# A change to a kernel

A Trainium2 kernel in raw Bass. Each change is traced through the code before it is run; then its result is given, and at the end why.

## The inputs

From the reference program:

~~~python
kernel_name = 'mk_early_fusion_d1_tok_img1024_r4_8daf4b'
~~~

The reference program's inputs, by name, type and shape:

~~~text
x: float32 [32, 3, 96, 96]
txt: float32 [32, 32, 256]
L0_tok_ln1_g: float32 [768]
L0_tok_ln1_b: float32 [768]
L0_tok_W_proj: float32 [768, 256]
L0_tok_b_proj: float32 [256]
L0_tok_ln2_g: float32 [256]
L0_tok_ln2_b: float32 [256]
L0_tok_cls_token: float32 [1, 1, 256]
L0_tok_pos_emb: float32 [1, 37, 256]
L0_attn_q_w: float32 [16, 64, 256]
L0_attn_q_b: float32 [16, 1, 64]
L0_attn_k_w: float32 [16, 64, 256]
L0_attn_k_b: float32 [16, 1, 64]
L0_attn_v_w: float32 [16, 64, 256]
L0_attn_v_b: float32 [16, 1, 64]
L0_attn_l_w: float32 [256, 1024]
L0_attn_l_b: float32 [1, 256]
L0_ffn_w_g: float32 [256, 8]
L0_ffn_c_fc: float32 [8, 256, 1024]
L0_ffn_c_proj: float32 [8, 1024, 256]
~~~

## The kernel

This version passes the check below. Parts that the changes do not touch are left out, as marked.

~~~python
from contextlib import ExitStack
import concourse.bass as bass
from concourse import mybir
F32 = mybir.dt.float32
F32R = mybir.dt.float32r
BF16 = mybir.dt.bfloat16
I32 = mybir.dt.int32
U32 = mybir.dt.uint32
ALU = mybir.AluOpType
ACT = mybir.ActivationFunctionType
AX = mybir.AxisListType.X
BATCH, SEQ, D = 32, 69, 256
NPATCH, NTXT, PD = 36, 32, 768
HEADS, HD = 16, 64
NEXP, FF, TOPK = 8, 1024, 2
# ... lines 16 to 20 left out
KD = D // 128
KP = PD // 128
KF = FF // 128
# ... lines 24 to 31 left out
GROUPS = BATCH // BPG
# ... lines 33 to 82 left out
class Step:
    def __init__(self, i, k=None, span=1):
        self.i, self.k, self.span = i, k, span
    def of(self, f):
        if self.k is None:
            return f(self.i)
        return self.k * (f(self.i + self.span) - f(self.i)) + f(self.i)
# ... lines 90 to 98 left out
def wait(eng, sem, step, f):
    assert step.k is None or f(step.i) >= 0
    if step.k is not None or f(step.i) > 0:
        eng.wait_ge(sem, step.of(f))
def wait_apart(eng, sem, step, f):
    wait(eng, sem, step, f)
    if step.k is not None:
# ... lines 106 to 137 left out
def program(nc, patches, txt, ln1_g, ln1_b, w_proj, b_proj, ln2_g, ln2_b, cls, pos,
# ... lines 139 to 142 left out
    with ctx:
        def sb(name, shape, dt=F32, stack=ctx):
            return stack.enter_context(nc.sbuf_tensor(name, shape, dt))
        def sem(name):
            return ctx.enter_context(nc.semaphore(name))
        pair = [ctx.enter_context(nc.psum_tensor(f"pair{i}", [128, 2, 512], F32)) for i in range(2)]
        lone = [ctx.enter_context(nc.psum_tensor(f"lone{i}", [128, 512], F32)) for i in range(2)]
        shared = [pair[1][:, 0, :], pair[1][:, 1, :], lone[1], lone[0]]
# ... lines 151 to 201 left out
        wl_hi = sb("wl_hi", [128, PAIRS, D], F32R, bmem)
# ... lines 203 to 229 left out
            a_mv = [sb(f"a_mv{i}", [128, 2], F32, amem) for i in range(4)]
            a_var = [sb(f"a_var{i}", [128, 1], F32, amem) for i in range(4)]
            stat_row = [sb(f"stat_row{i}", [2, 128], F32, amem) for i in range(2)]
            gain_bias = sb("gain_bias", [128, KP, 2], F32, amem)
            sums = sb("sums", [2, D], F32, amem)
            g1_sb = sb("g1_sb", [128, KP], F32, amem)
            b1_sb = sb("b1_sb", [128, KP], F32, amem)
            pT_hi = [pT_hi0, sb("pT_hi1", [128, KP, 128], F32R, amem)]
            pT_lo = [pT_lo0, sb("pT_lo1", [128, KP, 128], F32R, amem)]
            spin = sb("spin", [128, D], BF16, amem)
        flat0 = raw0[:, :]
        wq_raw = raw1[:, :].rearrange("p (k n) -> p k n", k=KD)
        wl_raw = flat0[:, 0:PAIRS * D].rearrange("p (k n) -> p k n", k=PAIRS)
        at = PAIRS * D
        wp_raw = flat0[:, at:at + KP * D].rearrange("p (k n) -> p k n", k=KP)
        at += KP * D
        patch = [flat0[:, at + i * PD:at + (i + 1) * PD] for i in range(3)] + [qkv[2 + i][:, :, :].rearrange("p c n -> p (c n)")[:, 0:PD] for i in range(2)]
        at += 2 * PD
        wp_hi = ctx0[0][:, :, :].rearrange("p c n -> p (c n)")[:, 0:KP * D].rearrange("p (k n) -> p k n", k=KP)
        wp_lo = ctx0[1][:, :, :].rearrange("p c n -> p (c n)")[:, 0:KP * D].rearrange("p (k n) -> p k n", k=KP)
        with ExitStack() as smem:
            expo = [sb(f"expo{i}", [SEQ, EACH, SEQ], F32, smem) for i in range(2)]
            vals = [sb(f"vals{i}", [SEQ, EACH, HD], F32, smem) for i in range(2)]
            top = sb("top", [SEQ, EACH], F32, smem)
            zsum = sb("zsum", [SEQ, EACH], F32, smem)
            zinv = sb("zinv", [SEQ, EACH], F32, smem)
            m_stat = sb("m_stat", [TR, TPG, 6], F32, smem)
            m_mv = sb("m_mv", [TR, TPG, 2], F32, smem)
            m_rs = sb("m_rs", [TR, TPG], F32, smem)
            xT_hi = [sb(f"xT_hi{i}", [128, KD, GT], F32R, smem) for i in range(2)]
            xT_lo = [sb(f"xT_lo{i}", [128, KD, GT], F32R, smem) for i in range(2)]
            x2T = raw1[:, KD * GT:2 * KD * GT].rearrange("p (k n) -> p k n", k=KD)
            xn = sb("xn", [TR, TPG, D], F32, smem)
            n_stat = sb("n_stat", [TR, TPG, 6], F32, smem)
            n_mv = sb("n_mv", [TR, TPG, 2], F32, smem)
            n_rs = sb("n_rs", [TR, TPG], F32, smem)
        bmem.close()
        with ExitStack() as cmem:
            raw_fc = sb("raw_fc", [128, KD, FF], F32, cmem)
            raw_pj = sb("raw_pj", [128, KF, D], F32, cmem)
            fc_hi = sb("fc_hi", [128, KD, FF], F32R, cmem)
            fc_lo = sb("fc_lo", [128, KD, FF], F32R, cmem)
            pj_hi = sb("pj_hi", [128, KF, D], F32R, cmem)
            pj_lo = sb("pj_lo", [128, KF, D], F32R, cmem)
            xe_hi = sb("xe_hi", [128, KD, CAP], F32R, cmem)
            xe_lo = sb("xe_lo", [128, KD, CAP], F32R, cmem)
            act_f = [sb(f"act_f{i}", [128, CAP], F32, cmem) for i in range(2)]
            act_hi = sb("act_hi", [128, KF, CAP], F32R, cmem)
            act_lo = sb("act_lo", [128, KF, CAP], F32R, cmem)
            yrow = [sb(f"yrow{i}", [XR, XT, D], F32, cmem) for i in range(2)]
        s_const, s_wp, s_gain, s_bp, s_small, s_wll, s_pos, s_ident, s_class, s_text = (
            sem(n) for n in ("s_const", "s_wp", "s_gain", "s_bp", "s_small", "s_wll", "s_pos", "s_ident", "s_class", "s_text"))
        s_texts = sem("s_texts")
        s_wql = [sem(f"s_wql{i}") for i in range(6)]
        s_patch = [sem(f"s_patch{i}") for i in range(PBUF)]
        s_rows = [sem(f"s_rows{i}") for i in range(4)]
        s_spin, s_zeros, s_half, s_masks, s_n_rs, s_m_rs = (
            sem(n) for n in ("s_spin", "s_zeros", "s_half", "s_masks", "s_n_rs", "s_m_rs"))
        s_a_ln, s_a_std, s_z_rs, s_turned, s_stat, s_pT, s_pT_hi, s_pT_lo, s_z, s_z1, s_z_ln, s_zmul, s_zrow = (
            sem(n) for n in ("s_a_ln", "s_a_std", "s_z_rs", "s_turned", "s_stat", "s_pT", "s_pT_hi", "s_pT_lo", "s_z", "s_z1", "s_z_ln",
                             "s_zmul", "s_zrow"))
        s_wp_hi, s_wp_lo, s_wq_hi, s_wq_lo, s_wq_lo2, s_wl_hi, s_wl_lo, s_gb, s_cs, s_sums = (
            sem(n) for n in ("s_wp_hi", "s_wp_lo", "s_wq_hi", "s_wq_lo", "s_wq_lo2", "s_wl_hi", "s_wl_lo", "s_gb", "s_cs", "s_sums"))
        s_full = [sem(f"s_full{i}") for i in range(BANKS)]
        s_free = [sem(f"s_free{i}") for i in range(BANKS)]
# ... lines 295 to 300 stand in the diff
                             "s_prob", "s_ids", "s_sent"))
        s_reach, s_in_row, s_spread, s_blank, s_parts = (
            sem(n) for n in ("s_reach", "s_in_row", "s_spread", "s_blank", "s_parts"))
        s_half_mid, s_half_gelu, s_half_hi, s_half_lo = (sem(n) for n in ("s_half_mid", "s_half_gelu", "s_half_hi", "s_half_lo"))
        s_part_of, s_wg_mid, s_last, s_denom, s_share = (sem(n) for n in ("s_part_of", "s_wg_mid", "s_last", "s_denom", "s_share"))
        s_fcl, s_pjl, s_fc_hi, s_fc_lo, s_pj_hi, s_pj_lo = (
            sem(n) for n in ("s_fcl", "s_pjl", "s_fc_hi", "s_fc_lo", "s_pj_hi", "s_pj_lo"))
        s_xg = [[sem(f"s_xg{i}_{h}") for h in range(2)] for i in range(2)]
        s_xe, s_xe_hi, s_xe_lo, s_mid, s_gelu, s_act_hi, s_act_lo, s_y, s_yrow, s_added = (
            sem(n) for n in ("s_xe", "s_xe_hi", "s_xe_lo", "s_mid", "s_gelu", "s_act_hi", "s_act_lo", "s_y", "s_yrow", "s_added"))
        y_banks = [lone[0], lone[1], pair[0][:, 0, :], pair[0][:, 1, :], lone[0], lone[1]]
        def use(kind, step, shift, c):
            bank = USE[(kind, step.i + shift, c)][0]
            return bank, lambda i: USE[(kind, i + shift, c)][1]
        def f32(ap):
            return ap.bitcast(F32)
        every = rows[:, :, :].rearrange("p (g t) d -> p t g d", t=TPG)
        block = ctx.enter_context(nc.Block())
        @block.sync
        def _(sp):
            def load_patch(i):
                sp.dma_start(patch[i], patches[i]).then_inc(s_patch[i], 16)
            def load_wq(n):
                w = slice(n * PIECE, (n + 1) * PIECE)
                sp.dma_start(wq_raw[:, :, w], w_qkv.rearrange("(k p) n -> p k n", p=128)[:, :, w]).then_inc(s_wql[n], 16)
            def move_rows(i):
                sp.wait_ge(s_zrow, i + 1)
                for n, m, t, r in PATCH_RUNS[i]:
                    sp.dma_start(rows[r:r + m, t, :], z_row[i % 4][n:n + m, :]).then_inc(s_rows[i % 4], 16)
            sp.dma_start(ident[:, :], ident_in).then_inc(s_ident, 16)
            load_patch(0)
            sp.dma_start(wp_raw, w_proj.rearrange("(k p) n -> p k n", p=128)).then_inc(s_wp, 16)
            sp.dma_start(g1_sb[:, :], ln1_g).then_inc(s_gain, 16)
            sp.dma_start(b1_sb[:, :], ln1_b).then_inc(s_gain, 16)
            load_patch(1)
            sp.wait_ge(s_zeros, 1)
            sp.dma_start(bp_sb[1:2, :], b_proj).then_inc(s_bp, 16)
            sp.dma_start(g2_sb[:, :], ln2_g.broadcast_to([128, D])).then_inc(s_small, 16)
            sp.dma_start(b2_sb[:, :], ln2_b.broadcast_to([128, D])).then_inc(s_small, 16)
            load_patch(2)
            load_wq(0)
            load_patch(3)
            load_wq(1)
            load_patch(4)
            load_wq(2)
            for b in range(BPG):
                t, r = divmod(b * SEQ, TR)
                sp.dma_start(every[r:r + 1, t, :, :], cls.unsqueeze(1).broadcast_to([1, GROUPS, D])).then_inc(s_class, 16)
            txt_seq = txt.rearrange("(g b) s d -> b s g d", b=BPG)
            def load_text(run, groups, done):
                b, n, r, t, m = run
                sp.dma_start(every[r:r + m, t, groups, :], txt_seq[b, n:n + m, groups, :]).then_inc(done, 16)
            load_wq(3)
            for run in TEXT_RUNS:
                load_text(run, slice(0, 1), s_text)
            load_wq(4)
            move_rows(0)
            load_wq(5)
            move_rows(1)
            load_text(TEXT_RUNS[0], slice(1, GROUPS), s_texts)
            load_text(TEXT_RUNS[1], slice(1, GROUPS), s_texts)
            move_rows(2)
            move_rows(3)
            move_rows(4)
            for run in TEXT_RUNS[2:]:
# ... lines 366 to 392 left out
            def stage_d(st):
                if st.i + 1 < NEXP:
                    nxt = st.of(lambda i: i + 1)
                    if st.i == 0 and st.k is None:
# ... lines 397 to 405 left out
        def _(pool):
# ... lines 407 to 438 left out
            def add_positions(st, shift):
                g = st.of(lambda i: i + shift)
                r = rows[:, g * TPG:(g + 1) * TPG, 0:D] if st.k is None else rows[:, bass.ds(g * TPG, TPG), 0:D]
# ... lines 442 to 463 left out
            for _, n, r, t, m in POS_RUNS:
# ... lines 465 to 491 left out
            def root_mid(st, shift):
# ... lines 493 to 496 left out
                t = slice(g * TPG, (g + 1) * TPG) if st.k is None else bass.ds(g * TPG, TPG)
# ... lines 498 to 512 left out
                                       prob[:, k, :].unsqueeze(2).broadcast_to([TR, TPG, NEXP]), ALU.mult).then_inc(s_prob, 1)
                before(5)
                pool.tensor_tensor(sent[:, :, D + 1:], part[:, 0, :, :], part[:, 1, :, :], ALU.add).then_inc(s_prob, 1)
            def store_x2(st, shift):
                wait(pool, s_prob, st, lambda i: 6 * (i + shift + 1))
                wait(pool, s_ids, st, lambda i: i + shift + 1)
                wait_apart(pool, s_x2, st, lambda i: i + shift + 1)
                g = st.of(lambda i: i + shift)
                pool.dma_start(x2_tile[:, bass.ds(g * TPG, TPG), :], sent[:, :, :]).then_inc(s_sent, 16)
            def spread(st, shift):
                def before(n):
                    wait(pool, s_spread, st, lambda i: SPREAD * (i + shift) + n)
                g = st.of(lambda i: i + shift)
                t = slice(g * TPG, (g + 1) * TPG) if st.k is None else bass.ds(g * TPG, TPG)
                wait(pool, s_reach, st, lambda i: i + shift + 1)
                pool.tensor_tensor(in_tile[:, :, :], reached[:, :, 0:XT], reached[:, :, 1:XT + 1], ALU.subtract)\
                    .then_inc(s_spread, 1)
                before(1)
                for n in range(PARTS):
                    pool.tensor_tensor(tile_id[:, :, n, :].rearrange("p (t k) s -> p t k s", k=TOPK),
                                       in_tile[:, :, :].rearrange("p (t k) s -> p t k s", k=TOPK),
                                       parts_of[:, t, n:n + 1].unsqueeze(3).broadcast_to([TR, TPG, TOPK, XT]), ALU.mult)\
                        .then_inc(s_spread, 1)
                before(3)
                if st.i + shift >= 1:
                    bank, nth = use("table", st, shift - 1, 0)
                    wait(pool, s_free[bank], st, nth)
                pool.tensor_tensor(in_spot[:, :, :, :],
                                   chosen[:, :, :, :].rearrange("p t k e -> p (t k) e").unsqueeze(3)
                                   .broadcast_to([TR, TPG * TOPK, NEXP, PARTS * XT]),
                                   tile_id[:, :, :, :].rearrange("p c n s -> p c (n s)").unsqueeze(2)
                                   .broadcast_to([TR, TPG * TOPK, NEXP, PARTS * XT]), ALU.mult).then_inc(s_spread, 1)
            def weigh_last():
                def before(n):
                    pool.wait_ge(s_prob, 6 * (GROUPS - 1) + n)
                pool.wait_ge(s_pick, PICKS * GROUPS)
                pool.tensor_tensor(gap[:, :], best[:, 1, :], best[:, 0, :], ALU.subtract).then_inc(s_share, 1)
                pool.wait_ge(s_share, 1)
                pool.tensor_tensor(gap[:, :], gap[:, :], m_rs[:, :], ALU.mult).then_inc(s_gap, 1)
                pool.wait_ge(s_egap, GROUPS)
                pool.tensor_tensor(denom[:, :], e_gap[:, :], minus1[0:TR, :], ALU.subtract).then_inc(s_denom, 1)
                pool.wait_ge(s_denom, 2)
                pool.tensor_tensor(prob[:, 1, :], prob[:, 0, :], e_gap[:, :], ALU.mult).then_inc(s_share, 1)
                pool.wait_ge(s_share, 2)
                for k in range(TOPK):
                    pool.tensor_tensor(part[:, k, :, :], chosen[:, :, k, :],
                                       prob[:, k, :].unsqueeze(2).broadcast_to([TR, TPG, NEXP]), ALU.mult).then_inc(s_prob, 1)
                before(2)
                pool.tensor_tensor(sent[:, :, D + 1:], part[:, 0, :, :], part[:, 1, :, :], ALU.add).then_inc(s_prob, 1)
            def stage_b(g):
                if g >= 2:
                    spread(Step(g), -2)
                if g + 1 < GROUPS:
                    root_in(Step(g), 1)
                if g == 0:
                    low_wq(5)
                    rows_here(PT - 1)
                if g + 2 < GROUPS:
                    add_positions(Step(g), 2)
                if g == 0:
                    pool.wait_ge(s_masks, 13)
                    pool.wait_ge(s_parts, 16)
                if g >= 1:
                    root_mid(Step(g), -1)
                    weigh(Step(g), -1)
# ... lines 578 to 589 stand in the diff
            def fetch(st, shift):
                p = (st.i + shift) % 2
                if st.k is not None or st.i + shift > 0:
                    pool.memset(xg[p][:, :, D:D + 1].bitcast(I32), FAR).then_inc(s_blank, 1)
                wait(pool, s_blank, st, lambda i: i + shift + 1)
                wait_apart(pool, s_found_ix, st, lambda i: i + shift + 1)
                for t, n in enumerate(SIZES):
# ... lines 597 to 602 stand in the diff
            def stage_d(st):
                p = st.i % 2
                wait_apart(pool, s_added, st, lambda i: 16 * XT * i)
                if st.i == 0:
                    pool.wait_ge(s_h2_out, 16 * GROUPS)
                if st.i + 1 < NEXP:
                    fetch(st, 1)
                for t, n in enumerate(SIZES):
                    wait_apart(pool, s_yrow, st, lambda i: XT * i + t + 1)
                    pool.indirect_dma_start(out, bass.IndirectOffsetOnAxis(ap=xg[p][0:n, t, D:D + 1].bitcast(U32), axis=0),
                                            yrow[p][0:n, t, :], None, bounds_check=TOKENS - 1, oob_is_err=False,
                                            compute_op=ALU.add).then_inc(s_added, 16)
            sweep(pool, stage_d, NEXP, 1, 1, 2)
        @block.scalar
        def _(act):
            def high_patches(i):
                act.wait_ge(s_pT, i + 1)
                if i >= 2:
                    act.wait_ge(s_z, i - 1)
                for h in range(2):
                    act.activation(pT_hi[i % 2][:, 3 * h:3 * h + 3, :],
                                   pair[i % 2][:, h, 0:384].rearrange("p (k n) -> p k n", k=3), ACT.Copy).then_inc(s_pT_hi, 1)
            def put_stats(i):
                act.wait_ge(s_turned, i + 1)
                if i >= 2:
                    act.wait_ge(s_z, i - 1)
                act.activation(stat_row[i % 2][:, :], vt_ps[0:2, 0:128], ACT.Copy).then_inc(s_stat, 1)
            def scale_rows(i):
                z = z_row[i % 4][:, :]
                act.wait_ge(s_z1, i + 1)
                act.wait_ge(s_z_rs, i + 1)
                act.activation(z, z, ACT.Copy, scale=z_rs[i % 2][:, 0:1]).then_inc(s_zmul, 1)
            def load_patch(i):
                act.wait_ge(s_pT, i - PBUF + 1)
                act.wait_ge(s_a_ln, A_LN * (i - PBUF) + 1)
                act.dma_start(patch[i % PBUF], patches[i]).then_inc(s_patch[i % PBUF], 16)
            def high_wq(n):
                w = slice(n * PIECE, (n + 1) * PIECE)
                act.wait_ge(s_wql[n], 16)
                act.activation(wq_hi[:, :, w], wq_raw[:, :, w], ACT.Copy).then_inc(s_wq_hi, 1)
            def put_qkv(m, j):
                bank, nth = USE[("qkv", m, j)]
                act.wait_ge(s_full[bank], nth)
                c = 3 * (m % UNITS) + j
                act.activation(qkv[m % RING][:, j, :], shared[bank][:, 0:GT], ACT.Identity,
                               bias=bq_sb[:, c:c + 1]).then_inc(s_free[bank], 1)
            def put_xT(st, shift, blocks=range(KD)):
                for c in blocks:
                    bank, nth = use("xt", st, shift, c)
                    wait(act, s_full[bank], st, nth)
                    act.activation(xT_hi[(st.i + shift) % 2][:, c, :], shared[bank][:, 0:GT], ACT.Copy).then_inc(s_xT_hi, 1)
            def put_exp(st, u):
                n = lambda i: UNITS * i + u + 1
                wait(act, s_sub, st, lambda i: n(i) + 1)
                e = expo[(u + 1) % 2][:, :, :]
                act.activation(e, e, ACT.Exp, scale=SCALE).then_inc(s_exp, 1)
            def put_ctx(st, u):
                wait(act, s_ctx, st, lambda i: UNITS * i + u + 1)
                act.activation(ctx_hi[st.i % 2][:, u, :], ct_ps[:, 0:GT], ACT.Copy).then_inc(s_c_hi, 1)
            def put_y(st, shift, blocks=range(KD)):
                for c in blocks:
                    bank, nth = use("proj", st, shift, c)
                    wait(act, s_full[bank], st, nth)
                    act.activation(yT[:, c, :], shared[bank][:, 0:GT], ACT.Identity,
                                   bias=bl_sb[:, c:c + 1]).then_inc(s_free[bank], 1)
# ... lines 668 to 711 left out
            def take_rows():
# ... lines 713 to 721 left out
                act.sem_inc(s_h2, 1)
# ... lines 723 to 747 left out
            def split_fc(st, shift, q):
                wait(act, s_fcl, st, lambda i: 16 * (i + shift + 1))
                wait(act, s_mid, st, lambda i: KF * (i + shift))
                w = slice(q * FF // 4, (q + 1) * FF // 4)
                act.activation(fc_hi[:, :, w], raw_fc[:, :, w], ACT.Copy).then_inc(s_fc_hi, 1)
            def split_pj(st, q):
                wait(act, s_pjl, st, lambda i: 16 * (i + 1))
                wait(act, s_y, st, lambda i: XT * i)
                w = slice(q * KF // 4, (q + 1) * KF // 4)
# ... lines 757 to 771 left out
            def first_gelu(f):
# ... lines 773 to 776 left out
                act.activation(act_f[f % 2][:, a:b], pair[f % 2][:, 0, 0:b - a], ACT.Gelu).then_inc(s_half_gelu, 1)
# ... lines 778 to 781 left out
            for f in range(EARLY, KF):
                first_gelu(f)
            def stage_d(st):
                first = st.i == 0 and st.k is None
                for f in range(KF):
                    wait(act, s_mid, st, lambda i: KF * i + f + 1)
                    wait(act, s_act_lo, st, lambda i: KF * i + f - 1)
                    if first and f < 2:
                        act.wait_ge(s_half_lo, KF - 1 + f)
                    for h, (a, b) in list(enumerate(HALVES))[first:]:
                        gelu = act.activation(act_f[f % 2][:, a:b], pair[f % 2][:, h, 0:b - a], ACT.Gelu)
# ... lines 793 to 801 left out
        def _(dve):
# ... lines 803 to 814 left out
            def low_patches(i):
                for h in range(2):
                    dve.wait_ge(s_pT_hi, 2 * i + h + 1)
                    dve.tensor_tensor(pT_lo[i % 2][:, 3 * h:3 * h + 3, :],
                                      pair[i % 2][:, h, 0:384].rearrange("p (k n) -> p k n", k=3),
# ... lines 820 to 836 left out
            def rows_of(st, shift):
                g = st.of(lambda i: i + shift)
                if st.k is None:
# ... lines 840 to 864 left out
            def low_xT(st, shift):
                for c in range(KD):
# ... lines 867 to 872 left out
                    dve.sem_inc(s_free[bank], 1)
            def take_max(st, u):
                sc = pair[0][0:SEQ, :, 0:GT].rearrange("s e (q k) -> s e q k", k=SEQ)
# ... lines 876 to 923 left out
            def residual(st, shift):
                g = st.of(lambda i: i + shift)
                parts = ((0, 1), (1, TPG))
                for n, (a, b) in enumerate(parts):
                    bank, nth = use("ytr", st, shift, n)
                    wait(dve, s_full[bank], st, nth)
                    src = rows[:, g * TPG + a:g * TPG + b, 0:D] if st.k is None else rows[:, bass.ds(g * TPG + a, b - a), 0:D]
                    dve.tensor_tensor(h2[:, a:b, :], shared[bank][0:TR, 0:(b - a) * D].rearrange("p (t d) -> p t d", d=D),
                                      src, ALU.add).then_inc(s_free[bank], 1)
            def norm_mid(st, shift):
# ... lines 934 to 936 left out
                dve.sem_inc(s_h2, 1)
# ... lines 938 to 1091 left out
                    norm_in(st, 1)
                if u == 1 and more:
                    norm_in_end(st, 1)
                if m + NOW < 6:
                    low_wq(m + NOW)
                if u in (3, 5) and g == 0:
                    low_wl(u // 2 - 1)
                if u == 2 and before:
                    residual(st, -1)
                    norm_mid(st, -1)
                if u == 3 and before:
                    norm_mid_end(st, -1)
                if u == 5 and before:
                    put_logits(st, -1)
                    pick(st, -1, 0)
                if u == (6 if more else 5) and before:
                    pick(st, -1, 1)
                if u == 7 and before and not more:
                    take_counts(st, -1)
                    put_place(st, -1)
                    put_row(st, -1)
            for m in range(ALL):
                unit(m)
            last = Step(GROUPS)
            low_ctx(Step(GROUPS - 1), UNITS - 1)
            add_table(last, -2)
            norm_last()
            put_logits(last, -1)
            pick(last, -1, 0)
            pick(last, -1, 1)
            norm_mid_end(last, -1)
            share_last()
            take_counts(last, -1)
            put_place(last, -1)
            put_row(last, -1)
            wide = [XR, NEXP, XT]
            dve.tensor_tensor(second[:, :, :], place_of[:, :, :], carry[:, 0:NEXP].unsqueeze(2).broadcast_to(wide), ALU.is_ge)\
                .then_inc(s_found, 1)
            add_table(last, -1)
            bank, nth = USE[("table", GROUPS - 1, 0)]
            dve.wait_ge(s_free[bank], nth)
            dve.scalar_tensor_tensor(token[:, :, :], table[:, :, 0, :], 128.0, table[:, :, 1, :], ALU.mult, ALU.add)\
                .then_inc(s_found, 1)
            dve.wait_ge(s_found, 2)
            dve.tensor_tensor(second[:, :, :], second[:, :, :], token[:, NEXP:, :], ALU.mult).then_inc(s_found, 1)
            dve.wait_ge(s_found, 3)
            dve.scalar_tensor_tensor(found[:, :, :], token[:, 0:NEXP, :], float(FAR), second[:, :, :], ALU.add, ALU.add)\
                .then_inc(s_found, 1)
            dve.wait_ge(s_found, FOUND)
            def index(st, shift):
                e = st.of(lambda i: i + shift)
                src = found[:, e, :] if st.k is None else found[:, bass.ds(e, 1), :].rearrange("p o t -> p (o t)")
                dve.tensor_copy(found_ix[(st.i + shift) % 2][:, :], src).then_inc(s_found_ix, 1)
            index(Step(0), 0)
            def low_fc(st, shift, q):
                wait(dve, s_fc_hi, st, lambda i: 4 * (i + shift) + q + 1)
                w = slice(q * FF // 4, (q + 1) * FF // 4)
                dve.tensor_tensor(fc_lo[:, :, w], raw_fc[:, :, w], f32(fc_hi[:, :, w]), ALU.subtract).then_inc(s_fc_lo, 1)
            def low_pj(st, q):
                wait(dve, s_pj_hi, st, lambda i: 4 * i + q + 1)
                w = slice(q * KF // 4, (q + 1) * KF // 4)
                dve.tensor_tensor(pj_lo[:, w, :], raw_pj[:, w, :], f32(pj_hi[:, w, :]), ALU.subtract).then_inc(s_pj_lo, 1)
            def low_xe(st, shift, c):
                for h in range(2):
                    n = 2 * c + h
                    a, b = HALVES[h]
# ... lines 1158 to 1163 stand in the diff
                a, b = HALVES[h]
                for c in range(KD):
                    dve.wait_ge(s_xe_hi, KD * h + c + 1)
                    dve.tensor_tensor(xe_lo[:, c, a:b], (vt_ps, ct_ps)[c][:, 0:b - a], f32(xe_hi[:, c, a:b]), ALU.subtract)\
                        .then_inc(s_xe_lo, 1)
            def first_act(f):
                a, b = HALVES[0]
                dve.wait_ge(s_half_gelu, f + 1)
                dve.tensor_copy(act_hi[:, f, a:b], act_f[f % 2][:, a:b]).then_inc(s_half_hi, 1)
                dve.wait_ge(s_half_hi, f + 1)
                dve.tensor_tensor(act_lo[:, f, a:b], act_f[f % 2][:, a:b], f32(act_hi[:, f, a:b]), ALU.subtract)\
                    .then_inc(s_half_lo, 1)
            low_first(0)
            dve.wait_ge(s_h2_out, 16 * GROUPS)
            for f in range(EARLY):
                first_act(f)
            low_first(1)
            for f in range(EARLY, KF):
                first_act(f)
            def stage_d(st):
                p = st.i % 2
                col = D + 1 + st.of(lambda i: i)
                if st.i + 1 < NEXP:
                    index(st, 1)
                def put_y(t):
                    wait(dve, s_y, st, lambda i: XT * i + t + 1)
                    n = SIZES[t]
                    w = xg[p][0:n, t, col:col + 1] if st.k is None else xg[p][0:n, t, bass.ds(col, 1)]
                    dve.tensor_scalar(yrow[p][0:n, t, :], y_banks[t][0:n, 0:D], w, None, ALU.mult).then_inc(s_yrow, 1)
                w = slice(*HALVES[1]) if st.i == 0 and st.k is None else slice(0, CAP)
                for f in range(KF):
                    wait(dve, s_gelu, st, lambda i: KF * i + f + 1)
                    if f == 0:
                        wait(dve, s_y, st, lambda i: XT * i)
                    dve.tensor_copy(act_hi[:, f, w], act_f[f % 2][:, w]).then_inc(s_act_hi, 1)
                    wait(dve, s_act_hi, st, lambda i: KF * i + f + 1)
                    dve.tensor_tensor(act_lo[:, f, w], act_f[f % 2][:, w], f32(act_hi[:, f, w]), ALU.subtract)\
                        .then_inc(s_act_lo, 1)
                    if f < 4:
                        low_pj(st, f)
                more = st.i + 1 < NEXP
                for t in range(XT // 2):
                    if more:
                        low_fc(st, 1, t)
                    put_y(t)
                if more:
                    low_fc(st, 1, 3)
                    low_xe(st, 1, 0)
                put_y(3)
                if more:
                    low_xe(st, 1, 1)
                for t in range(4, XT):
                    put_y(t)
                wait(dve, s_added, st, lambda i: 16 * XT * i)
                if st.k is not None:
                    dve.nop(nofuse=True)
            sweep(dve, stage_d, NEXP, 1, 1, 2)
        @block.tensor
        def _(pe):
            def three(dst, terms, first=True, last=True):
                for n, (l_hi, l_lo, r_hi, r_lo) in enumerate(terms):
                    pe.matmul(dst, l_hi, r_hi, start=(first and n == 0), stop=False)
                    pe.matmul(dst, l_hi, r_lo, start=False, stop=False)
                    done = pe.matmul(dst, l_lo, r_hi, start=False, stop=(last and n == len(terms) - 1))
                return done
            def turn_patches(i):
# ... lines 1230 to 1232 left out
                for k in range(KP):
                    done = pe.transpose(pair[i % 2][:, k // 3, k % 3 * 128:(k % 3 + 1) * 128],
# ... lines 1235 to 1241 left out
            def warm(n):
                for _ in range(n):
                    pe.matmul(ct_ps[:, 0:D], wp_hi[:, 0, 0:128], wp_hi[:, 0, :], start=True, stop=True)
            def spin_up(n):
                for _ in range(n):
# ... lines 1247 to 1312 left out
            def score(m):
# ... lines 1314 to 1316 left out
                for b in range(BPG):
                    s = slice(b * SEQ, (b + 1) * SEQ)
                    for e in range(2):
                        r = slice(HD * e, HD * (e + 1))
                        done = pe.matmul(pair[0][0:SEQ, e, s], qkv[m % RING][r, 1, s], qkv[m % RING][r, 0, s],
# ... lines 1322 to 1363 left out
            def spare(n):
                for _ in range(n):
                    pe.matmul(pair[0][:, 0, 0:D], wl_hi[:, 0, 0:128], wl_hi[:, 0, :], start=True, stop=True)
# ... lines 1367 to 1416 left out
            spin_up(8)
            sum_weights()
            turn_patches(1)
            turn_stats(0)
            spin_up(4)
            for i in range(PT):
                if i >= 1:
                    if i + 1 < PT:
                        turn_patches(i + 1)
                    turn_stats(i)
                if i == PT - 1:
                    turn_x(Step(0), 0)
                project(i)
                if 1 <= i <= NOW:
                    warm(WARM)
            for m in range(LEAD):
                for j in range(3):
                    project_qkv(m, j)
                    if (m, j) == (1, 0):
                        score(0)
            pe.wait_ge(s_const, 48)
            pe.wait_ge(s_masks, 5)
            def unit(m):
                g, u = divmod(m, UNITS)
                st = Step(g)
                more, before, blocks = g + 1 < GROUPS, g >= 1, m + LEAD < ALL
                turn_values(m)
                if m >= 1:
                    context(Step((m - 1) // UNITS), (m - 1) % UNITS)
                if m + 1 < ALL:
                    score(m + 1)
                if u == 4 and before:
                    turn_x2(st, -1)
                if u == 5 and before:
                    logit(st, -1, "x2t", x2T, wg_sb)
                if m == ALL - 2:
                    project_last(range(3))
                if m == ALL - 1:
                    project_last(range(3, 6))
                if blocks:
                    project_qkv(m + LEAD, 0)
                    project_qkv(m + LEAD, 1)
                if u == 2 and before:
                    turn_y(st, -1)
                if blocks:
                    project_qkv(m + LEAD, 2)
                if u == (7 if more else 6) and before:
                    count(st, -1)
                if u in (0, 1) and before:
                    project_out(g - 1, u)
                if u == 3 and g >= 2:
                    tabulate(st, -2)
                if u == 1 and g == 0:
                    average_gates()
                if u == 4 and more:
                    turn_x(st, 1)
            for m in range(ALL):
                unit(m)
            last = Step(GROUPS)
            context(Step(GROUPS - 1), UNITS - 1)
            project_last(range(UNITS - 2, UNITS - 1))
            pe.wait_ge(s_sub, ALL)
            spare(6)
            project_last(range(UNITS - 1, UNITS))
            tabulate(last, -2)
# ... lines 1482 to 1492 stand in the diff
                    n = 2 * c + h
                    wait(pe, s_xg[p][h], st, lambda i: 16 * XT // 2 * ((i + shift) // 2 + 1))
                    wait(pe, s_xe_lo, st, lambda i: 2 * KD * (i + shift) + n - 1)
                    for t in range(XT // 2):
                        m = SIZES[3 * h + t]
                        done = pe.transpose((vt_ps, ct_ps)[h][:, t * XR:t * XR + m],
                                            xg[p][0:m, 3 * h + t, c * 128:(c + 1) * 128], ident[0:m, 0:m])
                    done.then_inc(s_xe, 1)
            def turn_first(h):
                pe.wait_ge(s_xg[0][h], 16 * XT // 2)
                for c in range(KD):
                    if h:
                        pe.wait_ge(s_xe_lo, c + 1)
                    for t in range(XT // 2):
                        m = SIZES[3 * h + t]
                        done = pe.transpose((vt_ps, ct_ps)[c][:, t * XR:t * XR + m],
                                            xg[0][0:m, 3 * h + t, c * 128:(c + 1) * 128], ident[0:m, 0:m])
                    done.then_inc(s_xe, 1)
            def multiply(st, t, blocks):
                r = slice(t * XR, t * XR + SIZES[t])
                return three(y_banks[t][0:SIZES[t], 0:D],
                             [(act_hi[:, f, r], act_lo[:, f, r], pj_hi[:, f, :], pj_lo[:, f, :]) for f in blocks],
                             first=blocks[0] == 0, last=blocks[-1] == KF - 1)
            def expand(f, h):
                a, b = HALVES[h]
                w = slice(f * 128, (f + 1) * 128)
                return three(pair[f % 2][:, h, 0:b - a],
                             [(fc_hi[:, k, w], fc_lo[:, k, w], xe_hi[:, k, a:b], xe_lo[:, k, a:b]) for k in range(KD)])
            def expand_first(f):
                if f >= 2:
# ... lines 1523 to 1528 stand in the diff
                expand_first(f)
            turn_first(1)
            for f in range(EARLY, KF):
                expand_first(f)
            def stage_d(st):
                first = st.i == 0 and st.k is None
                wait(pe, s_xe_lo, st, lambda i: 2 * KD * (i + 1))
                wait(pe, s_fc_lo, st, lambda i: 4 * (i + 1))
                for f in range(KF):
                    wait(pe, s_gelu, st, lambda i: KF * i + f - 1)
                    if f == 0:
                        wait(pe, s_yrow, st, lambda i: XT * i - 2)
                    for h in range(first, 2):
                        done = expand(f, h)
                    done.then_inc(s_mid, 1)
                wait(pe, s_pj_lo, st, lambda i: 4 * (i + 1))
                if first:
# ... lines 1546 to 1557 stand in the diff
                    if t >= 4:
                        wait(pe, s_yrow, st, lambda i: XT * i + t - 3)
                    multiply(st, t, range(KF)).then_inc(s_y, 1)
            sweep(pe, stage_d, NEXP, 1, 1, 2)
def kernel(x, txt, L0_tok_ln1_g, L0_tok_ln1_b, L0_tok_W_proj, L0_tok_b_proj, L0_tok_ln2_g, L0_tok_ln2_b,
           L0_tok_cls_token, L0_tok_pos_emb, L0_attn_q_w, L0_attn_q_b, L0_attn_k_w, L0_attn_k_b,
           L0_attn_v_w, L0_attn_v_b, L0_attn_l_w, L0_attn_l_b, L0_ffn_w_g, L0_ffn_c_fc, L0_ffn_c_proj):
    import numpy as np
    import concourse.bacc as bacc
    from concourse.bass_utils import run_bass_kernel_spmd
    def blocks(w):
        return np.asarray(w).reshape(PAIRS, 128, -1)
    TOKEN_NO = np.arange(TOKENS).reshape(TILES, TR).T
    side = 96 // 16
    p = np.asarray(x).reshape(BATCH, 3, side, 16, side, 16).transpose(0, 2, 4, 3, 5, 1)
    p = p.reshape(PT, 128, PD)
    q, k, v = blocks(L0_attn_q_w), blocks(L0_attn_k_w), blocks(L0_attn_v_w)
    w_qkv = np.stack([q, k, v], 1).reshape(NQKV, 128, D).transpose(2, 0, 1).reshape(D, NQKV * 128)
    q, k, v = blocks(L0_attn_q_b), blocks(L0_attn_k_b), blocks(L0_attn_v_b)
    b_qkv = np.stack([q, k, v], 1).reshape(NQKV, 128).T
    inputs = dict(
        patches=p, txt=txt, ln1_g=np.asarray(L0_tok_ln1_g).reshape(KP, 128).T,
        ln1_b=np.asarray(L0_tok_ln1_b).reshape(KP, 128).T, w_proj=L0_tok_W_proj,
        b_proj=np.asarray(L0_tok_b_proj).reshape(1, D), ln2_g=np.asarray(L0_tok_ln2_g).reshape(1, D),
        ln2_b=np.asarray(L0_tok_ln2_b).reshape(1, D), cls=np.asarray(L0_tok_cls_token).reshape(1, D),
        pos=np.asarray(L0_tok_pos_emb).reshape(NPATCH + 1, D), w_qkv=w_qkv, b_qkv=b_qkv,
        w_l=np.asarray(L0_attn_l_w).T, b_l=np.asarray(L0_attn_l_b).reshape(KD, 128).T, w_g=L0_ffn_w_g,
        c_fc=L0_ffn_c_fc, c_proj=L0_ffn_c_proj, ident_in=np.eye(128, dtype=np.float32),
        id_parts=np.stack([TOKEN_NO // 128 - FAR // 128, TOKEN_NO % 128], 2).astype(np.float32))
    nc = bacc.Bacc("TRN2", target_bir_lowering=False, num_devices=1)
    arrays, args = {}, {}
    for name, a in inputs.items():
        arrays[name] = np.ascontiguousarray(a)
        args[name] = nc.dram_tensor(name, arrays[name].shape, mybir.dt.from_np(arrays[name].dtype), kind="ExternalInput").ap()
    out = nc.dram_tensor("out", (TOKENS, D), F32, kind="ExternalOutput").ap()
    program(nc, **args, out=out)
    r = run_bass_kernel_spmd(nc, [arrays], core_ids=[0])
    return r.results[0]["out"].reshape(BATCH, SEQ, D)
~~~

## The check

Each version is built for the chip and then run in the instruction-level simulator with its race detector on. The run must end, and the outputs must be finite and agree with the reference within bounds. A version can fail by a data race, a semaphore race, a deadlock, NaN or inf, wrong values, a read of memory that it has not written, or a refusal by the build. The simulator fills memory that was never written with NaN and refuses most reads of bytes that still belong to an earlier tile.

## Change 1, to the kernel above

~~~diff
--- before.py
+++ after.py
@@ -295,6 +295,7 @@
         s_h, s_n_ln, s_xn, s_xT_hi, s_xT_lo = (sem(n) for n in ("s_h", "s_n_ln", "s_xn", "s_xT_hi", "s_xT_lo"))
         s_vt, s_score, s_top, s_sub, s_exp, s_zs, s_zi, s_val, s_ctx, s_c_hi, s_c_lo = (
             sem(n) for n in ("s_vt", "s_score", "s_top", "s_sub", "s_exp", "s_zs", "s_zi", "s_val", "s_ctx", "s_c_hi", "s_c_lo"))
+        s_begun = sem("s_begun")
         s_h2, s_h2_out, s_m_ln, s_x2 = (sem(n) for n in ("s_h2", "s_h2_out", "s_m_ln", "s_x2"))
         s_pick, s_place, s_found, s_found_ix, s_chosen, s_rank, s_gap, s_egap, s_prob, s_ids, s_sent = (
             sem(n) for n in ("s_pick", "s_place", "s_found", "s_found_ix", "s_chosen", "s_rank", "s_gap", "s_egap",
@@ -578,12 +579,12 @@
                     store_x2(Step(g), -1)
             for g in range(GROUPS):
                 stage_b(g)
+            spread(Step(GROUPS), -2)
             pool.wait_ge(s_h2, GROUPS - 3)
             for i in range(2):
                 pool.memset(xg[i][:, :, :], 0.0).then_inc(s_zeros, 1)
             pool.wait_ge(s_zeros, 3)
             pool.memset(xg[0][:, :, D:D + 1].bitcast(I32), FAR).then_inc(s_blank, 1)
-            spread(Step(GROUPS), -2)
             root_mid(Step(GROUPS), -1)
             weigh_last()
             spread(Step(GROUPS), -1)
@@ -597,6 +598,8 @@
                     pool.indirect_dma_start(xg[p][0:n, t, :], None, x2_dram,
                                             bass.IndirectOffsetOnAxis(ap=found_ix[p][0:n, t:t + 1].bitcast(U32), axis=0),
                                             bounds_check=TOKENS - 1, oob_is_err=False).then_inc(s_xg[p][t * 2 // XT], 16)
+                    if t == 0 and st.k is None and st.i + shift == 0:
+                        pool.sem_inc(s_begun, 1)
             pool.wait_ge(s_sent, 16 * (GROUPS - 1))
             pool.wait_ge(s_last, 32)
             fetch(Step(0), 0)
@@ -1158,6 +1161,7 @@
                     wait(dve, s_xe_hi, st, lambda i: 2 * KD * (i + shift) + n + 1)
                     dve.tensor_tensor(xe_lo[:, c, a:b], (vt_ps, ct_ps)[h][:, 0:b - a], f32(xe_hi[:, c, a:b]), ALU.subtract)\
                         .then_inc(s_xe_lo, 1)
+            dve.wait_ge(s_begun, 1)
             for q in range(4):
                 low_fc(Step(0), 0, q)
             def low_first(h):
@@ -1482,11 +1486,11 @@
             spare(4)
             turn_y(last, -1)
             logit(last, -1, "proj", yT, wg_mid)
-            spare(20)
+            spare(18)
             count(last, -1)
-            spare(24)
+            spare(30)
             tabulate(last, -1)
-            spare(80)
+            spare(84)
             def turn_slots(st, shift, c):
                 p = (st.i + shift) % 2
                 for h in range(2):
@@ -1523,6 +1527,9 @@
                     pe.wait_ge(s_half_gelu, f - 1)
                 expand(f, 0).then_inc(s_half_mid, 1)
             turn_first(0)
+            pe.wait_ge(s_fc_hi, 4)
+            for _ in range(8):
+                pe.matmul(pair[0][:, 0, 0:D], fc_hi[:, 0, 0:128], fc_hi[:, 0, 0:D], start=True, stop=True)
             pe.wait_ge(s_xe_lo, KD)
             pe.wait_ge(s_fc_lo, 4)
             for f in range(EARLY):
@@ -1546,12 +1553,15 @@
                     pe.wait_ge(s_half_lo, KF)
                 for t in range(2):
                     wait(pe, s_yrow, st, lambda i: XT * i + t - 1)
+                together = 1 if st.i == NEXP - 1 and st.k is None else 2
                 for f in range(KF):
                     wait(pe, s_act_lo, st, lambda i: KF * i + f + 1)
-                    for t in range(2):
+                    for t in range(together):
                         done = multiply(st, t, range(f, f + 1))
                         if f == KF - 1:
                             done.then_inc(s_y, 1)
+                for t in range(together, 2):
+                    multiply(st, t, range(KF)).then_inc(s_y, 1)
                 for t in range(2, XT):
                     if t in (3, 4) and st.i + 1 < NEXP:
                         turn_slots(st, 1, t - 3)
~~~

### Trace

**Step 1. Hunks in order.**
- Hunk 1 adds the semaphore `s_begun`.
- Hunk 2 moves Pool's `spread(Step(GROUPS), -2)` from after the `xg` memsets to before them. It touches `in_tile`, `tile_id`, `in_spot`, `xg`, `s_spread`, `s_zeros`, `s_blank`.
- Hunk 3 makes Pool increment `s_begun` inside `fetch`, after the t = 0 gather of expert 0.
- Hunk 4 makes VectorE wait `s_begun >= 1` before the first `low_fc`.
- Hunk 5 alters the counts of `spare`: 20 to 18, 24 to 30, 80 to 84. The bank is `pair[0][:, 0]`, the operand `wl_hi`.
- Hunk 6 adds a TensorE wait on `s_fc_hi` and eight matmuls into `pair[0][:, 0, 0:D]`, reading `fc_hi`.
- Hunk 7 splits the down-projection of the last expert, so that t = 0 and t = 1 run one after the other. It touches `y_banks[0]`, `y_banks[1]`, `s_y`.

**Step 2. The semaphore.** The page on the architecture in the Trainium skill gives 256 semaphores per NeuronCore, the count on the core, of which some are reserved. The printed declarations come to well under 200. One more is no strain.

**Step 3. The moved `spread`.** With Step(GROUPS) and shift -2 it waits `s_reach >= GROUPS - 1` and, for `in_spot`, the free count of the table of group GROUPS - 3. Who supplies the first? VectorE's `take_counts`, `put_place`, `put_row` with shift -1 in the last unit (u = 7, `not more`), thus for group GROUPS - 2. Who supplies the second? `tabulate(st, -2)` at u = 3 of the last group, followed by VectorE's add.

Does either need the memsets that now come later? The memsets feed `s_zeros` (counts 2 and 3) and `s_blank` 1. The printed waiter on `s_zeros` outside Pool is SP's `sp.wait_ge(s_zeros, 1)` at the start, met by an earlier increment. `s_blank` is waited by Pool's own `fetch`. Neither gates the attention units in the printed lines.

The `s_spread` sequence is unchanged, since spread -2 still precedes spread -1. The memsets keep their guard `pool.wait_ge(s_h2, GROUPS - 3)` and simply run later, so earlier users of bytes under `xg` are no less finished. The FAR memset still waits for `s_zeros` 3, then `fetch` waits `s_blank` 1. Order among the three writes to `xg[0]` is intact.

**Step 4. `s_begun` and a possible cycle.** The increment is emitted when `t == 0 and st.k is None and st.i + shift == 0`. The first call, `fetch(Step(0), 0)`, satisfies this once. In `stage_d` the call is `fetch(st, 1)`, where the sum is at least 1. So there is exactly one increment, and the wait for 1 is met by that alone.

What must Pool pass before it? `s_sent >= 16 * (GROUPS - 1)`, `s_last >= 32`, `s_blank >= 1`, `s_found_ix >= 1`. The last comes from `index(Step(0), 0)`, which VectorE issues before the new `dve.wait_ge(s_begun, 1)`. `weigh_last` needs `s_pick`, `s_egap` and statistics, all from VectorE lines above or from ScalarE. Spread -1 needs `s_reach >= GROUPS`, from `put_place(last, -1)`, also above. VectorE's own wait on `table` for the last group sits before `index`, so spread -1 and TensorE's `tabulate(last, -1)` are done by then.

Could `s_last` depend on `s_fc_lo`, which is now delayed? Its issuer is in left-out lines. The printed `split_fc` waits only `s_fcl` and `s_mid`, not `s_fc_lo`. TensorE's first wait for `s_fc_lo` comes after `turn_first(0)`, which itself needs the gathers. Nothing printed puts `s_fc_lo` upstream of `s_last`.

The increment is not attached to the gather's completion, and the Trainium skill warns that a sequencer increment is no completion signal. Does anyone use it for data? `low_fc` reads `raw_fc` and `fc_hi`, ordered by its own `wait(dve, s_fc_hi, ...)`. The gathered rows keep `s_xg`. The increment is pacing only.

**Step 5. Spare counts.** `spare` writes `pair[0][:, 0, 0:D]` and reads `wl_hi`, at the same points between the same instructions as before. `spare(18)` drops two, the other calls add six and four. None carries an increment, so no count shifts. `wl_hi` lies in `bmem`, whose bytes `cmem` may reuse. Which tensor lands there is not printed. Every order that covers the last of 80 matmuls rests on the same earlier or later semaphore as the last of 84, as no instruction was placed on the other side of an increment.

**Step 6. The eight matmuls.** Bytes read: `fc_hi[:, 0, 0:128]` and `fc_hi[:, 0, 0:256]`. Their writer is `split_fc`, a quarter of the columns per increment of `s_fc_hi`. FF / 4 = 256, so count 4 covers both operands with room. Both operands are F32R on 128 partitions, the output is 128 by 256 fp32, 1 KiB inside one 2 KiB bank. That is legal.

Is the bank free? The last TensorE writers were the spares on the same queue, and PSUM writes land in issue order. Readers of `pair[0]` from the attention phase finished before the spares: the code waits `pe.wait_ge(s_sub, ALL)` ahead of the first `spare(6)`. The next reader is `first_gelu(0)`, which reads after `s_half_mid`, incremented by `expand(0, 0)`, issued after these eight. `turn_first` writes `vt_ps` and `ct_ps`, not this bank.

Do stale sums leak? `expand` begins with `start=True`, so it clears the bits and overwrites. No group is open in that bank.

Is there a later overwrite of `fc_hi`? `split_fc` for expert 1 waits `s_mid >= KF` = 8, produced by TensorE after the eight. Does the new wait block? ScalarE's four quarters need no `s_mid` for expert 0, and VectorE's `low_first(0)`, which supplies `s_xe_lo`, already comes after `low_fc`, so `s_fc_hi` 4 was upstream of the next wait anyway.

**Step 7. Last expert.** For st.i = 7 with k None, `together` is 1; a looped Step has k set and keeps 2. f = 0: `multiply(st, 0, range(0, 1))` with `first` true. f = 3: accumulates into `lone[0]`. f = 7: `last` true, `s_y` becomes 6·7 + 1 = 43, taking XT as 6 from the six `y_banks`. Then t = 1 runs `range(8)` into `lone[1]` and gives 44. The t = 2..5 products give 45 to 48.

VectorE's `put_y(t)` waits XT·7 + t + 1: 43, 44, as before. Is `lone[1]` free? The two `s_yrow` waits stay ahead of the loop: for t = 1, `s_yrow >= 42`, that is expert 6's row tile 5 copied out. Are the operands ready for t = 1? The f = 7 pass waited `s_act_lo >= 64`, and `s_pj_lo` was waited earlier. `put_y(0)` reading `lone[0]` while TensorE fills `lone[1]` meets a different bank. No expert follows to overwrite `act_hi`. The sum for t = 1 adds the same 24 products in the same order.

If `sweep` ended in a looped step, the old path would run; both are right.

**Step 8. Weighing.** No step left a fault. The riskiest new access is the write of `pair[0][:, 0, 0:D]` by the eight matmuls, closed by the queue order before `expand(0, 0)` and its `start=True`, with `pe.wait_ge(s_fc_hi, 4)` covering the operand. The riskiest wait is `s_begun`, closed by `index(Step(0), 0)` standing above it; the unseen issuer of `s_last` leaves a small doubt about deadlock. The forecast is that the version passes.

Verdict before the run: it passes the check (chance of passing: 88 in 100).

### Result

The version passed the check. It also gave the right result on a Trainium2 chip.

## Why change 1 passed

A near version failed with a data race:

~~~text
RaceCondition: Single-core race (core 0)
WRITE(xe_hi) without proper synchronization with prior op READ(wl_hi) which is PE instruction #3560, but this WRITE is only synchronized with PE instructions through #3555.
Prior Instruction I-9010 :  PE Matmult out=[dt.float32@pair0_set:[[1024, 128], [1, 256]]] in=[dt.float32r@wl_hi_set:[[2048, 128], [1, 256]], dt.float32r@wl_hi_set:[[2048, 128], [1, 128]]] start_tensor_calc=True stop_tensor_calc=True tile_size=(128, 128) tile_position=(0, 0) 
[cut]
~~~

From that version to this one:

~~~diff
--- before.py
+++ after.py
@@ -1528,5 +1528,7 @@
                 expand(f, 0).then_inc(s_half_mid, 1)
             turn_first(0)
-            spare(8)
+            pe.wait_ge(s_fc_hi, 4)
+            for _ in range(8):
+                pe.matmul(pair[0][:, 0, 0:D], fc_hi[:, 0, 0:128], fc_hi[:, 0, 0:D], start=True, stop=True)
             pe.wait_ge(s_xe_lo, KD)
             pe.wait_ge(s_fc_lo, 4)
~~~

The weakest place is the eight pacing matmuls after `turn_first(0)`. Only their operand and the wait before them differ from the near version.

There, `spare(8)` read `wl_hi`. That tensor comes from `bmem`, which `bmem.close()` ends before `cmem` allocates `xe_hi`. The message reports a write of `xe_hi` against that read, so the two share bytes. The write is ordered after TensorE only through #3555, while the read is #3560. The write's own waits are in left-out lines; likely they rest on `s_xe`, whose increments sit on the transposes of `turn_first(0)`. A matmul issued after those increments is not covered by them.

This version reads `fc_hi` instead, live in `cmem`. `pe.wait_ge(s_fc_hi, 4)` puts the read after all four quarters. The next printed writer, `split_fc` for expert 1, holds at `wait(act, s_mid, st, lambda i: KF * (i + shift))`, and `s_mid` rises only in `stage_d`, behind the eight on TensorE. The bank is safe too: `expand(0, 0)` follows on the same queue with `start=True`, and the Trainium skill's PSUM page says matmuls write in issue order.

The rule, from message and code: a late read of recycled bytes is covered by an increment on it, or on a later compute instruction of its engine, for which the next writer waits. The earlier `spare` calls keep `wl_hi` but stand before `turn_first(0)`.

The trace in hindsight. The forecast was right. Step 6 decided it: it names the writer of `fc_hi`, the wait for 4, and the `s_mid` wait that holds back the next writer. Step 5 came close to the near fault, noting that `bmem` bytes are reused but that "Which tensor lands there is not printed"; the message now names `xe_hi`. Recounted, the `s_y` values 43 to 48, `s_yrow` 42, `s_act_lo` 64 and the 24 products hold. Step 4 on the issuer of `s_last`, step 3 on who raises `s_reach`, step 6 on the wait in `first_gelu`, and step 7 on how `sweep` ends rested on left-out lines. The pass shows no deadlock, which settles the `s_begun` and `s_last` doubt for this program.

To carry over. When filler matmuls are added after a phase change, check whose bytes their operands occupy now, and that the next writer of those bytes is ordered behind an increment on the last filler matmul or on a compute instruction issued after it, rather than on one before it.
